# Attention softmax-sum reciprocals: direct DMA reshaping, one broadcast load, one more pool-added chunk, and a retimed schedule across the engines

A Trainium2 kernel in raw Bass, reviewed for correctness before it was run.

## The reference

~~~python
import numpy as np
import jax
import jax.numpy as jnp
def _softmax(x, axis=-1):
    return jax.nn.softmax(x, axis=axis)
def _gelu(x):
    return jax.nn.gelu(x, approximate=True)
def _silu(x):
    return jax.nn.silu(x)
def _sigmoid(x):
    return jax.nn.sigmoid(x)
def _layernorm(x, axis=-1, eps=1e-05):
    m = jnp.mean(x, axis=axis, keepdims=True)
    v = jnp.var(x, axis=axis, keepdims=True)
    return (x - m) / jnp.sqrt(v + eps)
def _scatter_add(tgt, idx, src, axis=0):
    return tgt.at[idx].add(src)
def _segment_sum(src, seg, n):
    return jax.ops.segment_sum(src, seg, n)
kernel_name = 'mk_prb_d1_jaxref_r4_046dae'
def setup_inputs(seed: int=0):
    np.random.seed(seed)
    _w = jnp.asarray
    def _L0_attn_setup():
        import jax, jax.numpy as jnp
        import numpy as np
        D_MODEL = 1024
        N_HEADS = 32
        HEAD_DIM = D_MODEL // N_HEADS
        CLIP_QKV = 8.0
        ALIBI_BIAS_MAX = 8.0
        LN_EPS = 1e-05
        def _alibi_slopes(n_heads: int, bias_max: float) -> jnp.ndarray:
            next_pow2 = 2 ** int(np.ceil(np.log2(n_heads)))
            m = np.arange(1, next_pow2 + 1, dtype=np.float32) * (bias_max / next_pow2)
            slopes = 1.0 / np.power(2.0, m)
            if next_pow2 != n_heads:
                slopes = np.concatenate([slopes[1::2], slopes[::2]])[:n_heads]
            return jnp.asarray(slopes)
        def _layer_norm(x, w, b):
            mu = jnp.mean(x, axis=-1, keepdims=True)
            var = jnp.mean(jnp.square(x - mu), axis=-1, keepdims=True)
            return (x - mu) * jax.lax.rsqrt(var + LN_EPS) * w + b
        key = jax.random.key(seed)
        ks = jax.random.split(key, 3)
        B, S = (1, 512)
        hidden_states = jax.random.normal(ks[0], (B, S, D_MODEL), dtype=jnp.float32)
        Wqkv = jax.random.normal(ks[1], (3 * D_MODEL, D_MODEL), dtype=jnp.float32) * 0.02
        Wout = jax.random.normal(ks[2], (D_MODEL, D_MODEL), dtype=jnp.float32) * 0.02
        return {'hidden_states': hidden_states, 'Wqkv': Wqkv, 'q_ln_w': jnp.ones((D_MODEL,), jnp.float32), 'q_ln_b': jnp.zeros((D_MODEL,), jnp.float32), 'k_ln_w': jnp.ones((D_MODEL,), jnp.float32), 'k_ln_b': jnp.zeros((D_MODEL,), jnp.float32), 'Wout': Wout}
    _L0_attn_in = _L0_attn_setup()
    def _L0_ffn_setup():
        import jax, jax.numpy as jnp
        import numpy as np
        def binarize_weight(W):
            alpha = jnp.mean(jnp.abs(W), axis=tuple(range(1, W.ndim)), keepdims=True)
            return alpha * jnp.sign(W)
        key = jax.random.key(seed)
        k1, k2, k3 = jax.random.split(key, 3)
        B, S, D_IN, D_OUT = (4, 512, 1024, 1024)
        x = jax.random.normal(k1, (B, S, D_IN), dtype=jnp.float32)
        weight_real = jax.random.normal(k2, (D_OUT, D_IN), dtype=jnp.float32)
        bias = jax.random.normal(k3, (D_OUT,), dtype=jnp.float32)
        return {'x': x, 'weight_real': weight_real, 'bias': bias}
    _L0_ffn_in = _L0_ffn_setup()
    _d = {'L0_attn_hidden_states': _L0_attn_in['hidden_states'], 'L0_attn_Wqkv': _L0_attn_in['Wqkv'], 'L0_attn_q_ln_w': _L0_attn_in['q_ln_w'], 'L0_attn_q_ln_b': _L0_attn_in['q_ln_b'], 'L0_attn_k_ln_w': _L0_attn_in['k_ln_w'], 'L0_attn_k_ln_b': _L0_attn_in['k_ln_b'], 'L0_attn_Wout': _L0_attn_in['Wout'], 'L0_ffn_weight_real': _L0_ffn_in['weight_real'], 'L0_ffn_bias': _L0_ffn_in['bias']}
    _x0 = _d['L0_attn_hidden_states']
    _d['L0_attn_hidden_states'] = jax.random.normal(jax.random.fold_in(jax.random.key(seed), 1), (2, 1024, 1024), dtype=_x0.dtype)
    del _x0
    return _d
def reference(L0_attn_hidden_states, L0_attn_Wqkv, L0_attn_q_ln_w, L0_attn_q_ln_b, L0_attn_k_ln_w, L0_attn_k_ln_b, L0_attn_Wout, L0_ffn_weight_real, L0_ffn_bias):
    def _L0_attn_ref(hidden_states, Wqkv, q_ln_w, q_ln_b, k_ln_w, k_ln_b, Wout):
        import jax, jax.numpy as jnp
        import numpy as np
        D_MODEL = 1024
        N_HEADS = 32
        HEAD_DIM = D_MODEL // N_HEADS
        CLIP_QKV = 8.0
        ALIBI_BIAS_MAX = 8.0
        LN_EPS = 1e-05
        def _alibi_slopes(n_heads: int, bias_max: float) -> jnp.ndarray:
            next_pow2 = 2 ** int(np.ceil(np.log2(n_heads)))
            m = np.arange(1, next_pow2 + 1, dtype=np.float32) * (bias_max / next_pow2)
            slopes = 1.0 / np.power(2.0, m)
            if next_pow2 != n_heads:
                slopes = np.concatenate([slopes[1::2], slopes[::2]])[:n_heads]
            return jnp.asarray(slopes)
        def _layer_norm(x, w, b):
            mu = jnp.mean(x, axis=-1, keepdims=True)
            var = jnp.mean(jnp.square(x - mu), axis=-1, keepdims=True)
            return (x - mu) * jax.lax.rsqrt(var + LN_EPS) * w + b
        B, S, _ = hidden_states.shape
        qkv = jnp.einsum('bsd,ed->bse', hidden_states, Wqkv)
        qkv = jnp.clip(qkv, -CLIP_QKV, CLIP_QKV)
        q, k, v = jnp.split(qkv, [D_MODEL, 2 * D_MODEL], axis=-1)
        q = _layer_norm(q, q_ln_w, q_ln_b)
        k = _layer_norm(k, k_ln_w, k_ln_b)
        q = q.reshape(B, S, N_HEADS, HEAD_DIM)
        k = k.reshape(B, S, N_HEADS, HEAD_DIM)
        v = v.reshape(B, S, N_HEADS, HEAD_DIM)
        scale = HEAD_DIM ** (-0.5)
        scores = jnp.einsum('bqhd,bkhd->bhqk', q, k) * scale
        slopes = _alibi_slopes(N_HEADS, ALIBI_BIAS_MAX)
        pos = jnp.arange(S)
        rel = (pos[None, :] - pos[:, None]).astype(jnp.float32)
        scores = scores + slopes[None, :, None, None] * rel[None, None]
        causal = pos[None, :] <= pos[:, None]
        scores = jnp.where(causal[None, None], scores, jnp.float32(-1e+30))
        probs = jax.nn.softmax(scores, axis=-1)
        out = jnp.einsum('bhqk,bkhd->bqhd', probs, v).reshape(B, S, D_MODEL)
        return jnp.einsum('bsd,ed->bse', out, Wout)
    def _L0_ffn_ref(x, weight_real, bias):
        import jax, jax.numpy as jnp
        import numpy as np
        def binarize_weight(W):
            alpha = jnp.mean(jnp.abs(W), axis=tuple(range(1, W.ndim)), keepdims=True)
            return alpha * jnp.sign(W)
        W = binarize_weight(weight_real)
        return jnp.einsum('bsi,oi->bso', x, W) + bias
    x = L0_attn_hidden_states
    xn = _layernorm(x, axis=-1)
    x = x + _L0_attn_ref(xn, L0_attn_Wqkv, L0_attn_q_ln_w, L0_attn_q_ln_b, L0_attn_k_ln_w, L0_attn_k_ln_b, L0_attn_Wout) + _L0_ffn_ref(xn, L0_ffn_weight_real, L0_ffn_bias)
    return x
_drawn_inputs = setup_inputs
def setup_inputs(seed=0):
    import zlib
    import numpy as np
    out = dict(_drawn_inputs(seed))
    spreads = {'L0_attn_q_ln_w': (1.0, 0.6),
     'L0_attn_q_ln_b': (0.0, 0.8),
     'L0_attn_k_ln_w': (1.0, 0.6),
     'L0_attn_k_ln_b': (0.0, 0.8)}
    factors = {'L0_attn_Wqkv': 8.0, 'L0_attn_Wout': 8.0}
    for name, (base, spread) in spreads.items():
        noise = np.random.default_rng([zlib.crc32(name.encode()), seed]).standard_normal(out[name].shape)
        drawn = base * np.exp(spread * noise) if base else spread * noise
        out[name] = jnp.asarray(drawn.astype(out[name].dtype))
    for name, factor in factors.items():
        out[name] = (out[name] * factor).astype(out[name].dtype)
    return out
~~~

## The kernel before

This version passed the check below.

Parts that the change does not touch are left out, as marked.

~~~python
from contextlib import ExitStack
import concourse.bass as bass
from concourse import mybir
F32, F16, BF16, U16 = mybir.dt.float32, mybir.dt.float16, mybir.dt.bfloat16, mybir.dt.uint16
ALU = mybir.AluOpType
ACT = mybir.ActivationFunctionType
AX = mybir.AxisListType.X
P = 128
BATCH, SEQ, DM = 2, 1024, 1024
HEADS, DH = 32, 32
TOK = BATCH * SEQ
NT = TOK // P
KT = DM // P
QT = SEQ // P
HALF = 512
LN_EPS = 1e-5
CLIP = 8.0
SX = 256.0
SW = 256.0
GH = 4
NG = HEADS // GH
GROUPS = BATCH * NG
RING = 2
def ready(n, ring=RING):
    return n + 1 + ring
def slot_free(n):
    return n + 1
def stored(j):
    return 16 * j + 16
def tile_loop(eng, step):
    step(0, 0, 0, first=True)
    with eng.Fori(0, NT // 2 - 1) as it:
        step(it * 2 + 1, 1, it)
        step(it * 2 + 2, 0, it + 1)
    step(NT - 1, 1, NT // 2 - 1)
def staggered_loop(eng, step):
    for t in range(2):
        step(t, t, 0, t)
    with eng.Fori(1, NT // 2 - 1) as it:
        for p in range(2):
            step(it * 2 + p, p, it, None)
    for t in range(NT - 2, NT):
        step(t, t % 2, t // 2, t)
def build_program(nc, x, wqkv_t, wout_t, wffn_t, ffn_bias, q_w, q_b, k_w, k_b,
                  ident_h, ident_b, mask_nat, mask_tr, q_fill, k_fill, k_extra, out):
    q_scr = nc.dram_tensor("q_scr", [HEADS, 2 * DH, TOK], F16, kind="Internal").ap()
    k_scr = nc.dram_tensor("k_scr", [HEADS, 2 * DH, TOK], F16, kind="Internal").ap()
    v_scr = nc.dram_tensor("v_scr", [NT, P, HEADS * DH], F32, kind="Internal").ap()
    s_scr = nc.dram_tensor("s_scr", [2 * GROUPS, GH, HALF], F32, kind="Internal").ap()
    r_scr = nc.dram_tensor("r_scr", [2 * GROUPS, GH, HALF], F32, kind="Internal").ap()
    base_scr = nc.dram_tensor("base_scr", [NT, P, DM], F32, kind="Internal").ap()
    ctx = ExitStack()
    with ctx:
        WORDS = 52864
        arena = ctx.enter_context(nc.sbuf_tensor("arena", [P, WORDS], F32))
        small = ctx.enter_context(nc.sbuf_tensor("small", [P, 288], F32))
        def f32(at, n):
            return arena[:, at:at + n]
        def f16(at, n):
            return arena[:, at:at + n // 2].bitcast(F16)
        at = 0
        idh = f16(at, P); at += P // 2
        idb = arena[:, at:at + P // 2].bitcast(BF16); at += P // 2
        mnat = arena[:, at:at + HALF // 2].bitcast(BF16); at += HALF // 2
        mtr = arena[:, at:at + P // 2].bitcast(BF16); at += P // 2
        ones = f32(at, P); at += P
        START = at
        at = START
        xnt = f16(at, KT * 2 * TOK).rearrange("p (t k s c) -> p t k s c", t=NT, k=KT, s=2)
        at += KT * TOK
        wsl = [f16(at + s * KT * DM, KT * 2 * DM).rearrange("p (k s n) -> p k s n", k=KT, s=2)
               for s in range(2)]; at += 2 * KT * DM
        wf = [f32(START + KT * TOK + KT * DM + j * DM, DM) for j in range(KT)]
        stage = [f32(at + s * HALF, HALF) for s in range(2)]; at += 2 * HALF
        asum = [f32(at, DM)]; at += DM
        xc = [f32(at + s * DM, DM) for s in range(2)]; at += 2 * DM
        u = [f32(at + s * DM, DM) for s in range(2)]; at += 2 * DM
# ... lines 78 to 96 left out
        STACKS = 3
# ... lines 98 to 100 left out
        PSLOTS = 4
        PW = GH * HALF
# ... lines 103 to 105 left out
        vg = [f32(at + s * DM, DM).rearrange("p (t j d) -> p t j d", t=QT, j=GH) for s in range(2)]; at += 2 * DM
        os_sb = [f32(at + s * DM, DM).rearrange("p (a q) -> p a q", a=2) for s in range(2)]; at += 2 * DM
        rb = [os_sb[s][:, 1, :] for s in range(2)]
        ot_at = [W1_AT + s * DM for s in range(12)] + [at + s * DM for s in range(2)]
        at += 2 * DM
        assert at <= W0_AT and W1_AT + 12 * DM <= stack_at[0]
        ot_at += [vst_at + s * DM for s in range(2)]
        ot = [f16(a, 2 * SEQ).rearrange("p (s t) -> p s t", s=2) for a in ot_at]
# ... lines 114 to 116 left out
        row_b = [f16(at + s * P // 2, P) for s in range(2)]; at += P
        rin = [f32(at + s * 16, 16) for s in range(2)]; at += 32
        rout = [f32(at + s * 16, 16) for s in range(2)]; at += 32
        ones_w = f32(at, DH); at += DH
        assert at <= WORDS, at
        basec = [f32(turn_at + s * DM, DM) for s in range(2)]
# ... lines 123 to 127 left out
        mv = [small[:, 24 + 2 * s:26 + 2 * s] for s in range(2)]
        var_eps = [small[:, 28 + s:29 + s] for s in range(2)]
        rs = [small[:, 30 + s:31 + s] for s in range(2)]
        nb = [small[:, 32 + s:33 + s] for s in range(2)]
        expo, eps_x, eps_qk, plus_sx, minus_sx = (small[:, c:c + 1] for c in range(44, 49))
        plain = [small[:, 49 + s:50 + s] for s in range(2)]
        minus = [small[:, 51 + s:52 + s] for s in range(2)]
        ps = ctx.enter_context(nc.psum_tensor("ps", [P, 8, HALF], F32))
        def banks(b, n):
            return ps[:, b:b + n, :].rearrange("p b n -> p (b n)")
        def bank16(b):
            return ps[:, b, :].bitcast(F16)
        def sem(name):
            return ctx.enter_context(nc.semaphore(name))
        const_ld = sem("const_ld")
        bc_ld = sem("bc_ld")
        bias_ld = sem("bias_ld")
        wf_ld = [sem(f"wf_ld{j}") for j in range(KT)]
        x_ld = [sem(f"x_ld{s}") for s in range(2)]
        w_ld = [sem(f"w_ld{s}") for s in range(2)]
        base_st = [sem(f"base_st{s}") for s in range(2)]
        t_st = [sem(f"t_st{s}") for s in range(2)]
        v_st = [sem(f"v_st{s}") for s in range(2)]
        v_ld = [sem(f"v_ld{s}") for s in range(2)]
        stack_ld = [sem(f"stack_ld{s}") for s in range(STACKS)]
        fill_ld = sem("fill_ld")
        rowa_ld = sem("rowa_ld")
        rowb_ld = sem("rowb_ld")
        s_st = sem("s_st")
        s_ld = sem("s_ld")
        r_st = sem("r_st")
        r_ld = sem("r_ld")
        base_ld = [sem(f"base_ld{s}") for s in range(2)]
        out_st = [sem(f"out_st{s}") for s in range(2)]
        setup = sem("setup")
        ones_set = sem("ones_set")
        alpha_set = sem("alpha_set")
        nb_part = sem("nb_part")
        w_hi = sem("w_hi")
        w_lo = sem("w_lo")
        sign_done = sem("sign_done")
        abs_done = sem("abs_done")
        asump_done = sem("asump_done")
        asumv_done = sem("asumv_done")
        alpha_sum = sem("alpha_sum")
        bn_part = sem("bn_part")
        stats = sem("stats")
        ve_done = sem("ve_done")
        pow_done = sem("pow_done")
        rstd_done = sem("rstd_done")
        xn_done = sem("xn_done")
        xh_done = sem("xh_done")
        xl_done = sem("xl_done")
        xt_done = sem("xt_done")
        xth_out = sem("xth_out")
        xtl_out = sem("xtl_out")
        mm_done = sem("mm_done")
# ... lines 185 to 203 left out
        oh_done = sem("oh_done")
        ol_done = sem("ol_done")
        xres_done = sem("xres_done")
        resid_done = sem("resid_done")
        c_done = sem("c_done")
        c_out = sem("c_out")
        w_src = [None, wqkv_t[:, 0:DM], wqkv_t[:, DM:2 * DM], wqkv_t[:, 2 * DM:3 * DM], wout_t]
        F, Q, K, V, WO = range(5)
        LNQ = {Q: "q", K: "k"}
        PIECES = []
        for j in range(GH):
            PIECES += [(j, [(0, 0, P, 0), (1, 0, 2 * P, P)]), (j, [(2, 0, 3 * P, 0)]), (j, [(3, 0, 4 * P, 0)])]
        NA = len(PIECES)
        for j in range(GH):
            PIECES += [(j, [(i, 0, HALF, 0)]) for i in range(4, QT)]
            PIECES += [(j, [(4, HALF, P, 0), (5, HALF, 2 * P, P)]), (j, [(6, HALF, 3 * P, 0)]),
                       (j, [(7, HALF, 4 * P, 0)])]
        ROWB, ROWA = 2, NA + 3
        ITEMS = len(PIECES) + 2
        RB = 3
        NATB, TRB, O_BANK, S_BANK = (4, 5, 6), (7, 0, 1), 2, 3
        CHUNKS = [(0, t) for t in range(QT // 2)] + [(1, t) for t in range(QT)]
        NC = len(CHUNKS)
        QB_END = (QT // 2 - 1, NC - 1)
        def span(c):
            qb, t = CHUNKS[c]
            at = max(0, P * t - HALF * qb)
            return qb, t, at, HALF - at
        NATS = [3, 4, 3, 2, 5, 5, 3, 4, 4, 4, 3, 2]
        assert sum(NATS) == ITEMS
        PV_AFTER = {(0, 3): [-2], (2, 1): [-1], (3, 0): [0], (4, 2): [1], (5, 2): [2], (6, 2): [3],
                    (7, 1): [4], (7, 3): [5], (8, 3): [6], (9, 3): [7, 8], (11, 0): [9]}
        def due(c, j):
            return sum(NATS[:c]) + NATS[c] * (j + 1) // GH
        ADDED = (1, 2, 4, 6)
        DIRECT = [qb == 0 or t not in ADDED for qb, t in CHUNKS]
        ADDS = len(ADDED) - 1
        def adds_for(k):
            n, c = k // NC, k % NC
            return 0 if DIRECT[c] else ADDS * n + max(1, ADDED.index(CHUNKS[c][1]))
        V_FIRST = NT - 4
        def use(s, pos):
            return ITEMS * s + pos - (1 if s or pos > ROWB else 0)
        def piece_at(pos):
            return PIECES[pos - (pos > ROWB) - (pos > ROWA)]
        def due_in_v(t, k):
            return (ITEMS * ((t - V_FIRST) * (KT - 1) + k + 1)) // ((NT - V_FIRST) * (KT - 1))
        def blk_no(n, qb):
            return 2 * n + qb
        def need(eng, s, v):
            if v > 0:
                eng.wait_ge(s, v)
        SCALE = float(DH) ** -0.5
        LOADS = 7
        def load_part(eng, n, part):
            b, h0, s = n // NG, n % NG * GH, n % STACKS
            toks = slice(b * SEQ, (b + 1) * SEQ)
            hq = q_scr[h0:h0 + GH, :, toks].rearrange("j r t -> r j t")
            hk = k_scr[h0:h0 + GH, :, toks].rearrange("j r t -> r j t")
            if part == 0:
                dst, src = ks[s][0:DH], hk[0:DH]
            elif part == 1:
                dst, src = ks[s][DH:3 * DH], hk
            elif part == 2:
                dst, src = ks[s][3 * DH:3 * DH + 3], k_extra[h0:h0 + GH].rearrange("j r t -> r j t")
            else:
                a, again = (part - 3) // 2, (part - 3) % 2
                cols = slice(a * HALF, (a + 1) * HALF)
                if again:
                    dst, src = qs[s][2 * DH:3 * DH, a], hq[0:DH, :, cols]
                else:
                    dst, src = qs[s][0:2 * DH, a], hq[:, :, cols]
            eng.dma_start(dst, src).then_inc(stack_ld[s], 16)
        def stack_loaded(n):
            return 16 * LOADS * (n // STACKS + 1)
        def load_vg(eng, n):
            b, g = n // NG, n % NG
            eng.dma_start(vg[n % 2].rearrange("p t j d -> p t (j d)"),
                          v_scr[b * QT:(b + 1) * QT, :, g * GH * DH:(g + 1) * GH * DH]
                          .rearrange("t p c -> p t c")).then_inc(v_ld[n % 2], 16)
        block = ctx.enter_context(nc.Block())
        @block.sync
        def _(sp):
# ... lines 287 to 289 left out
            def load_w(blk, t, p, j):
                sp.wait_ge(w_hi, slot_free(t + NT * (blk - 1)))
                sp.wait_ge(w_lo, slot_free(t + NT * (blk - 1)))
                sp.dma_start(stage[p], w_src[blk][bass.ds(j * P, P), p * HALF:(p + 1) * HALF])\
                  .then_inc(w_ld[p], 16)
            def store_base(t, p):
# ... lines 296 to 309 left out
            for dst, src in ((ln_w["q"], q_w), (ln_b["q"], q_b), (ln_w["k"], k_w), (ln_b["k"], k_b)):
                sp.dma_start(dst, src.partition_broadcast(P)).then_inc(bc_ld, 16)
            load_w(Q, 2, 0, 1)
            load_x(3, 1, 1)
            with sp.Fori(1, NT // 2 - 1) as j:
                load_w(Q, j * 2 + 1, 1, j)
                load_x(j * 2 + 2, 0, j + 1)
                store_base(j * 2 - 2, 0)
                load_w(Q, j * 2 + 2, 0, j + 1)
                load_x(j * 2 + 3, 1, j + 1)
                store_base(j * 2 - 1, 1)
            load_w(Q, NT - 1, 1, NT // 2 - 1)
            for t in range(NT - 4, NT):
                store_base(t, t % 2)
            for blk in (K, V):
                with sp.Fori(0, NT // 2) as j:
                    for p in range(2):
                        load_w(blk, j * 2 + p, p, j)
            def store_v(t, p):
                sp.wait_ge(mm_out, ready(t + NT * V))
                sp.dma_start(v_scr[bass.ds(t, 1), :, :].rearrange("o p n -> p (o n)"),
                             vst[p]).then_inc(v_st[p], 16)
            def row_a_in(n):
                sp.wait_ge(nat_out, use(n, ROWA) + 1 + RB)
                sp.dma_start(qs[n % STACKS][P - 1:P, 0], row_a[n % 2][0:16, :]).then_inc(rowa_ld, 16)
            def row_b_in(n):
                sp.wait_ge(nat_out, (use(n + 1, ROWB) if n < GROUPS - 1 else use(GROUPS, 0)) + 1 + RB)
                sp.dma_start(qs[n % STACKS][P - 1:P, 1], row_b[n % 2][0:16, :]).then_inc(rowb_ld, 16)
            def sums_out(m):
                sp.wait_ge(s_out, m + 1)
                sp.dma_start(s_scr[m], os_sb[m % 2][0:P:DH, 1, :]).then_inc(s_st, 16)
                sp.wait_ge(s_st, 16 * (m + 1))
                need(sp, rec_done, m - 1)
                sp.dma_start(rin[m % 2], s_scr[m].rearrange("j (a q) -> (j a) q", q=16)).then_inc(s_ld, 16)
            def recips_in(m):
                sp.wait_ge(rec_done, m + 1)
                sp.dma_start(r_scr[m].rearrange("j (a q) -> (j a) q", q=16), rout[m % 2]).then_inc(r_st, 16)
                sp.wait_ge(r_st, 16 * (m + 1))
                need(sp, on_done, m - 1)
                for j in range(GH):
                    sp.dma_start(rb[m % 2][j * DH:(j + 1) * DH, :], r_scr[m, j].partition_broadcast(DH))\
                      .then_inc(r_ld, 16)
            def load_base(t, p):
                need(sp, c_out, t - 1)
                sp.dma_start(basec[p], base_scr[t]).then_inc(base_ld[p], 16)
                sp.dma_start(xres[p], x[t * P:(t + 1) * P, :]).then_inc(base_ld[p], 16)
            def store_out(t, p):
                sp.wait_ge(c_out, t + 1)
                sp.dma_start(out[t * P:(t + 1) * P, :], outc[p]).then_inc(out_st[p], 16)
            for t in range(2):
                load_w(WO, t, t, 0)
            for s in range(2):
                sp.wait_ge(t_st[s], stored(NT))
            for s in range(STACKS):
                sp.dma_start(qs[s][3 * DH:P].rearrange("p a j t -> p (a j t)"), q_fill).then_inc(fill_ld, 16)
                sp.dma_start(ks[s][3 * DH:P].rearrange("p j t -> p (j t)"), k_fill).then_inc(fill_ld, 16)
            sp.wait_ge(fill_ld, 16 * 2 * STACKS)
            for n in range(STACKS):
                for part in range(LOADS):
                    load_part(sp, n, part)
            store_v(0, 0)
            for t in range(2, NT):
                load_w(WO, t, t % 2, t // 2)
                store_v(t - 1, 1 - t % 2)
            row_a_in(0)
            store_v(NT - 1, 1)
            sp.wait_ge(mm_done, NT * 4)
            for n in range(2):
                for s in range(2):
                    sp.wait_ge(v_st[s], stored(QT // 2))
                load_vg(sp, n)
            for n in range(GROUPS):
                row_b_in(n)
                if n > 0:
                    sums_out(blk_no(n - 1, 1))
                    recips_in(blk_no(n - 1, 1))
                if n < GROUPS - 1:
                    row_a_in(n + 1)
                sums_out(blk_no(n, 0))
                recips_in(blk_no(n, 0))
            sp.wait_ge(st_done, NC * GH * (GROUPS - 2))
            for t in range(2):
                load_base(t, t)
            sp.wait_ge(st_done, NC * GH * (GROUPS - 1))
            sp.dma_start(bias, ffn_bias.partition_broadcast(P)).then_inc(bias_ld, 16)
            sums_out(blk_no(GROUPS - 1, 1))
            recips_in(blk_no(GROUPS - 1, 1))
            for t in range(2, NT):
                load_base(t, t % 2)
# ... lines 399 to 404 left out
        def _(pool):
            for s in (rstd_done, lo_done):
                pool.sem_inc(s, RING)
            for col, value in ((expo, -0.5), (eps_x, LN_EPS), (eps_qk, LN_EPS * (SX * SW) ** 2),
                               (plus_sx, SX), (minus_sx, -SX)):
                nc.gpsimd.memset(col, value).then_inc(setup, 1)
            pool.wait_ge(setup, 5)
            def variance_plus(g, p, eps):
                pool.wait_ge(stats, ready(g))
                nc.gpsimd.tensor_tensor(var_eps[p], mv[p][:, 1:2], eps, ALU.add).then_inc(ve_done, 1)
                pool.wait_ge(ve_done, g + 1)
            def f_step(t, p):
                variance_plus(t, p, eps_x)
                nc.gpsimd.tensor_tensor(plain[p], var_eps[p], expo, ALU.pow).then_inc(pow_done, 1)
                pool.wait_ge(pow_done, t + 1)
                pool.wait_ge(xn_done, slot_free(t))
                nc.gpsimd.tensor_tensor(minus[p], plain[p], minus_sx, ALU.mult)
                nc.gpsimd.tensor_tensor(rs[p], plain[p], plus_sx, ALU.mult).then_inc(nb_part, 1)
                pool.wait_ge(nb_part, t + 1)
                nc.gpsimd.tensor_tensor(nb[p], mv[p][:, 0:1], minus[p], ALU.mult).then_inc(rstd_done, 1)
            for t in range(2):
                f_step(t, t)
            for j in range(1, KT // 2):
                pool.wait_ge(abs_done, j + 1)
                if j > 1:
                    pool.wait_ge(asump_done, j - 1)
                nc.gpsimd.tensor_tensor(asum[0], wf[0] if j == 1 else asum[0], wf[j], ALU.add)\
                  .then_inc(asump_done, 1)
            with pool.Fori(1, NT // 2) as i:
                for p in range(2):
                    f_step(i * 2 + p, p)
            for blk in (Q, K):
                def qk_step(t, p, j, first=False):
                    g, q = t + NT * blk, t + NT * (blk - 1)
                    variance_plus(g, p, eps_qk)
                    pool.wait_ge(u_done, slot_free(q))
                    nc.gpsimd.tensor_tensor(rs[p], var_eps[p], expo, ALU.pow).then_inc(rstd_done, 1)
                    pool.wait_ge(hi_done, ready(q))
                    nc.gpsimd.tensor_tensor(qhl[p][:, :, 1, :],
                                            u[p].rearrange("p (h d) -> p h d", h=HEADS),
                                            qhl[p][:, :, 0, :], ALU.subtract).then_inc(lo_done, 1)
                tile_loop(pool, qk_step)
            def o_norm(n, qb):
                m = blk_no(n, qb)
                pool.wait_ge(r_ld, 16 * GH * (m + 1))
                o = os_sb[m % 2][:, 0, :]
                nc.gpsimd.tensor_tensor(o, o, rb[m % 2], ALU.mult).then_inc(on_done, 1)
            def o_low(n, qb):
                m = blk_no(n, qb)
                pool.wait_ge(oh_done, m + 1)
                if (n, qb) == (0, 0):
                    for s in range(2):
                        pool.wait_ge(v_st[s], stored(NT // 2))
                part = [ot[n][:, s, qb * HALF:(qb + 1) * HALF] for s in range(2)]
                nc.gpsimd.tensor_tensor(part[1], os_sb[m % 2][:, 0, :], part[0], ALU.subtract).then_inc(ol_done, 1)
            def add_in(n, c):
                qb, t, at, w = span(c)
                k = n * NC + c
                pool.wait_ge(exp_done, GH * (k + 1))
                if t == ADDED[1]:
                    need(pool, pv_done, n * NC)
                need(pool, add_done, adds_for(k) - 1)
                former = p32[(k - 1) % PSLOTS] if t == ADDED[1] else acc[:, :, at:HALF]
                nc.gpsimd.tensor_tensor(acc[:, :, at:HALF], former, p32[k % PSLOTS][:, :, 0:w], ALU.add)\
                  .then_inc(add_done, 1)
            for n in range(GROUPS):
                for c in range(NC):
                    if not DIRECT[c] and CHUNKS[c][1] > ADDED[0]:
                        add_in(n, c)
                    if n > 0:
                        if c == 0:
                            o_norm(n - 1, 0)
                        if c == 3:
                            o_low(n - 1, 0)
                        if c == 5:
                            o_norm(n - 1, 1)
                        if c == 10:
                            o_low(n - 1, 1)
            for qb in range(2):
                o_norm(GROUPS - 1, qb)
                o_low(GROUPS - 1, qb)
            pool.wait_ge(bias_ld, 16)
            for t in range(NT):
                p = t % 2
                pool.wait_ge(base_ld[p], 32 * (t // 2 + 1))
                nc.gpsimd.tensor_tensor(basec[p], basec[p], xres[p], ALU.add).then_inc(xres_done, 1)
                pool.wait_ge(xres_done, t + 1)
                nc.gpsimd.tensor_tensor(basec[p], basec[p], bias, ALU.add).then_inc(resid_done, 1)
        @block.scalar
        def _(act):
            for s in (w_hi, xn_done, xh_done, xth_out, hi_done, qt_out):
                act.sem_inc(s, RING)
            for s in (*t_st, *v_st):
                act.sem_inc(s, 16)
            def split_hi(blk, t, p, j):
                act.wait_ge(w_ld[p], j * 16 + (16 * KT * (blk - 1) + 16))
                nc.scalar.activation(wsl[blk % 2][:, bass.ds(j, 1), 0, p * HALF:(p + 1) * HALF]
                                     .rearrange("p o n -> p (o n)"), stage[p], ACT.Copy, scale=SW)\
                  .then_inc(w_hi, 1)
            def xt_high(t, p):
                act.wait_ge(xt_done, ready(t))
                nc.scalar.activation(xnt[:, bass.ds(t, 1), :, 0, :].rearrange("p o k c -> p (o k) c"),
                                     bank16(4 + 2 * p).rearrange("p (k t) -> p k t", k=KT), ACT.Copy)\
                  .then_inc(xth_out, 1)
            def normalize_x(t, p, j):
# ... lines 510 to 572 left out
                w = span(c)[3]
                if j == 0:
                    need(act, pv_done, k - PSLOTS + 1)
                    need(act, add_done, adds_for(k - PSLOTS))
                act.wait_ge(st_done, x + 1)
                nc.scalar.activation(p32[k % PSLOTS][:, j, 0:w], ps[:, TRB[x % RB], 0:w],
                                     ACT.Exp, scale=SCALE).then_inc(exp_done, 1)
            def os_copy(n, qb):
                m = blk_no(n, qb)
                act.wait_ge(pv_done, n * NC + QB_END[qb] + 1)
                need(act, ol_done, m - 1)
                nc.scalar.activation(os_sb[m % 2][:, 0, :], ps[:, O_BANK, :], ACT.Copy).then_inc(o_out, 1)
                nc.scalar.activation(os_sb[m % 2][:, 1, :], ps[:, S_BANK, :], ACT.Copy).then_inc(s_out, 1)
            def o_high(n, qb):
                m = blk_no(n, qb)
                act.wait_ge(on_done, m + 1)
                if (n, qb) == (0, 0):
                    for s in range(2):
                        act.wait_ge(v_st[s], stored(NT // 2))
                nc.scalar.activation(ot[n][:, 0, qb * HALF:(qb + 1) * HALF], os_sb[m % 2][:, 0, :], ACT.Copy)\
                  .then_inc(oh_done, 1)
            act.wait_ge(mm_done, NT * 4)
            act.wait_ge(w_lo, ready(NT * 4 - 1))
            for n in range(GROUPS):
                for c in range(NC):
                    for j in range(GH):
                        exps(n, c, j)
                        if n > 0:
                            if (c, j) == (2, 0):
                                o_high(n - 1, 0)
                            if (c, j) == (2, 1):
                                os_copy(n - 1, 1)
                            if (c, j) == (9, 0):
                                o_high(n - 1, 1)
                            if (c, j) == (2, 3) and n < GROUPS - 1:
                                if n == 1:
                                    for s in range(2):
                                        act.wait_ge(v_st[s], stored(NT // 2))
                                load_vg(act, n + 1)
                            if j == 3 and 3 <= c < 3 + LOADS and n + 2 < GROUPS:
                                load_part(act, n + 2, c - 3)
                        if (c, j) == (6, 2):
                            os_copy(n, 0)
            o_high(GROUPS - 1, 0)
            os_copy(GROUPS - 1, 1)
            o_high(GROUPS - 1, 1)
        @block.vector
        def _(dve):
            for s in (w_lo, stats, xl_done, xtl_out, mm_out, u_done):
                dve.sem_inc(s, RING)
            dve.sem_inc(nat_out, RB)
            for s in base_st:
                dve.sem_inc(s, 16)
            nc.vector.memset(ones_w, SW).then_inc(ones_v, 1)
            nc.vector.memset(ones, 1.0).then_inc(ones_set, 1)
            def split_lo(blk, t, p, j):
                dve.wait_ge(w_hi, ready(t + NT * (blk - 1)))
                part = [wsl[blk % 2][:, bass.ds(j, 1), s, p * HALF:(p + 1) * HALF]
                        .rearrange("p o n -> p (o n)") for s in range(2)]
                nc.vector.scalar_tensor_tensor(part[1], stage[p], SW, part[0], ALU.mult, ALU.subtract)\
                  .then_inc(w_lo, 1)
            def statistics(g, p, between):
                for c in range(2):
                    ins = nc.vector.bn_stats(bst[p][:, 6 * c:6 * c + 6], xc[p][:, c * HALF:(c + 1) * HALF])
                ins.then_inc(bn_part, 1)
                dve.wait_ge(bn_part, g + 1)
# ... lines 639 to 717 left out
            def maxima(s, pos):
                j, parts = piece_at(pos)
                dve.wait_ge(nat_done, use(s, pos) + 1)
                for i, key, width, col in parts:
                    at = j * 4 + (i if i < 4 else 16 + i - 4 if key == 0 else 32 + i - 4)
                    tile = ps[:, NATB[use(s, pos) % RB], col:col + width]
                    if key + width == P * (i + 1):
                        ins = nc.vector.tensor_tensor_reduce(tile, tile, mnat[:, HALF - width:HALF], scale=-1.0,
                                                             scalar=3e38, op0=ALU.add, op1=ALU.min,
                                                             accum_out=negm[s % 2][:, at:at + 1])
# ... lines 728 to 739 left out
                if pos == ROWB:
                    if s > 0:
                        row_out(s - 1, use(s, ROWB), row_b, rowb_ld)
                elif pos == ROWA:
                    row_out(s, use(s, ROWA), row_a, rowa_ld)
                else:
                    maxima(s, pos)
                    if pos == ITEMS - 1:
                        both_halves(s)
            for t in range(NT):
                p, j = t % 2, t // 2
                if t >= V_FIRST:
                    for pos in range(due_in_v(t, -1), due_in_v(t, KT - 2)):
                        nat_item(0, pos)
                dve.wait_ge(v_st[p], stored(j))
                clipped(t + NT * V, p, vst)
                split_lo(WO, t, p, j)
            def recips(n, qb):
                m = blk_no(n, qb)
                dve.wait_ge(s_ld, 16 * (m + 1))
                need(dve, r_st, 16 * (m - 1))
                nc.vector.reciprocal(rout[m % 2], rin[m % 2]).then_inc(rec_done, 1)
            for n in range(GROUPS):
                for pos in range(ITEMS):
                    if n < GROUPS - 1:
                        nat_item(n + 1, pos)
                    elif pos == 0:
                        row_out(n, use(GROUPS, 0), row_b, rowb_ld)
                    if pos == 15 and n > 0:
                        recips(n - 1, 1)
                    if pos == 31:
                        recips(n, 0)
            def c_out_step(t, p):
                dve.wait_ge(c_done, t + 1)
                dve.wait_ge(resid_done, t + 1)
                need(dve, out_st[p], 16 * (t // 2))
                nc.vector.scalar_tensor_tensor(outc[p], banks(4 + 2 * p, 2), 1.0 / (SX * SW), basec[p],
                                               ALU.mult, ALU.add).then_inc(c_out, 1)
            recips(GROUPS - 1, 1)
            c_out_step(0, 0)
            for t in range(1, NT):
                c_out_step(t, t % 2)
        @block.tensor
        def _(pe):
            for s in (xt_done, qt_done):
                pe.sem_inc(s, RING)
            pe.wait_ge(const_ld, 16 * 4)
            def turn_x(t, p):
                pe.wait_ge(xl_done, ready(t))
                pe.wait_ge(xth_out, slot_free(t))
                pe.wait_ge(xtl_out, slot_free(t))
                for c, part in enumerate((xh[p], xl[p])):
                    for k in range(KT):
                        ins = nc.tensor.transpose(bank16(4 + 2 * p + c)[:, k * P:(k + 1) * P],
                                                  part[:, k * P:(k + 1) * P], idh)
                ins.then_inc(xt_done, 1)
            def product(dst, lhs, wparts, passes, between=None):
                order = [(a, b) for a in range(2) for b in range(2) if (a, b) in passes]
                for k in range(KT):
                    for a, b in order:
                        for c in range(2):
                            ins = nc.tensor.matmul(dst[c], lhs(k, a),
                                                   wparts[:, k, b, c * HALF:(c + 1) * HALF],
                                                   start=(k == 0 and (a, b) == order[0]),
                                                   stop=(k == KT - 1 and (a, b) == order[-1]))
                    if between and k < KT - 1:
                        between(k)
                return ins
            THREE = ((0, 0), (0, 1), (1, 0))
            TWO = ((0, 0), (1, 0))
# ... lines 810 to 825 left out
            for c in range(2):
                for s in range(2):
                    ins = nc.tensor.matmul(ps[:, 2 + c, :], ones, asum[s][:, c * HALF:(c + 1) * HALF],
                                           start=(s == 0), stop=(s == 1))
            ins.then_inc(alpha_sum, 1)
# ... lines 831 to 899 left out
            def scores(n, c, j):
                x = (n * NC + c) * GH + j
                qb, t, at, w = span(c)
                q, k = qs[n % STACKS], ks[n % STACKS]
                q0 = qb * HALF + at
                need(pe, exp_done, x - RB + 1)
                dst = ps[:, TRB[x % RB], 0:w]
# ... lines 907 to 912 left out
            def with_v(k):
# ... lines 914 to 922 left out
                def dst(bank, j, at):
                    return ps[j * DH:(j + 1) * DH, bank, at:HALF]
                for j in range(GH):
                    ins = nc.tensor.matmul(dst(O_BANK, j, at), v[:, t, j, :], p[:, j, 0:w], start=first, stop=last)
                if first:
                    need(pe, s_out, blk_no(n, qb))
                if DIRECT[c]:
                    for j in range(GH):
                        ins = nc.tensor.matmul(dst(S_BANK, j, at), ones_w, p[:, j, 0:w],
                                               start=first, stop=last and qb == 0)
                if last and qb == 1:
                    pe.wait_ge(add_done, ADDS * (n + 1))
                    for j in range(GH):
# ... lines 936 to 938 left out
            pe.wait_ge(ones_v, 1)
            for n in range(GROUPS):
                pe.wait_ge(rowa_ld, 16 * (n + 1))
                for c in range(NC):
                    if c == QB_END[0] + 1:
                        pe.wait_ge(rowb_ld, 16 * (n + 1))
                    for j in range(GH):
                        scores(n, c, j)
                        if n < GROUPS - 1:
                            for pos in range(due(c, j - 1), due(c, j)):
                                nat_item(n + 1, pos)
                        elif (c, j) == (0, 0):
                            row_b_turn(n, use(GROUPS, 0))
                        for late in PV_AFTER.get((c, j), []):
                            if n > 0 or late >= 0:
                                with_v(n * NC + late)
            def out_product(t):
# ... lines 956 to 959 left out
                product([ps[:, 4 + 2 * (t % 2) + c, :] for c in range(2)],
                        lambda k, a: ot[b * NG + k][:, a, i * P:(i + 1) * P],
                        wo, THREE).then_inc(c_done, 1)
            pe.wait_ge(nat_out, use(GROUPS, 0) + 1 + RB)
            out_product(0)
            for k in range(GROUPS * NC - 2, GROUPS * NC):
                with_v(k)
            pe.wait_ge(exp_done, GROUPS * NC * GH)
            for t in range(1, NT):
                out_product(t)
_INS = ["L0_attn_hidden_states", "L0_attn_Wqkv", "L0_attn_Wout", "L0_ffn_weight_real", "L0_ffn_bias",
        "L0_attn_q_ln_w", "L0_attn_q_ln_b", "L0_attn_k_ln_w", "L0_attn_k_ln_b"]
def _constants():
# ... lines 973 to 975 left out
    nat = np.where(later, -1e30, 0.0)
    q_fill = np.zeros((DH, GH * SEQ), np.float16)
    q_fill[0:3] = 1.0
    k_fill = np.zeros((DH, GH * SEQ), np.float16)
    k_fill[DH - 1] = 1.0
    slopes = 1.0 / np.power(2.0, np.arange(1, HEADS + 1, dtype=np.float32) * (8.0 / HEADS))
    rest = slopes[:, None].astype(np.float64) * (np.arange(SEQ) - SEQ // 2)[None, :] * np.sqrt(float(DH))
    k_extra = np.zeros((HEADS, 3, SEQ), np.float16)
    for r in range(3):
        k_extra[:, r] = rest.astype(np.float16)
        rest = rest - k_extra[:, r].astype(np.float64)
    def bf(v):
        return (v.astype(np.float32).view(np.uint32) >> 16).astype(np.uint16)
    return {"ident_h": eye.astype(np.float16), "ident_b": bf(eye), "mask_nat": bf(np.concatenate([np.zeros((P, HALF - P)), nat], axis=1)),
            "mask_tr": bf(nat.T.copy()), "q_fill": q_fill, "k_fill": k_fill, "k_extra": k_extra}
def kernel(**inputs):
# ... lines 992 to 1007 left out
    args = [nc.dram_tensor(f"in_{n}", v.shape, mybir.dt.from_np(v.dtype), kind="ExternalInput").ap()
            for n, v in arrays.items()]
    out = nc.dram_tensor("out_dram", (TOK, DM), F32, kind="ExternalOutput").ap()
# ... lines 1011 to 1014 left out
~~~

## The change

The change shortens the path from the softmax row sums to the normalised attention output. The sums now go from `os_sb` straight into the `[128, 16]` layout `rin` without a DRAM bounce, and one broadcast DMA fills `rb` where four did before. A further key chunk (t = 3) of the second query half is summed on the pool engine, so the tensor engine skips its ones-matmul. `NATS`, `PV_AFTER` and the places of `o_norm`, `o_low`, `o_high`, `os_copy` and `recips` are retimed to keep all engines busy.

~~~diff
--- before.py
+++ after.py
@@ -45,9 +45,8 @@
                   ident_h, ident_b, mask_nat, mask_tr, q_fill, k_fill, k_extra, out):
     q_scr = nc.dram_tensor("q_scr", [HEADS, 2 * DH, TOK], F16, kind="Internal").ap()
     k_scr = nc.dram_tensor("k_scr", [HEADS, 2 * DH, TOK], F16, kind="Internal").ap()
     v_scr = nc.dram_tensor("v_scr", [NT, P, HEADS * DH], F32, kind="Internal").ap()
-    s_scr = nc.dram_tensor("s_scr", [2 * GROUPS, GH, HALF], F32, kind="Internal").ap()
     r_scr = nc.dram_tensor("r_scr", [2 * GROUPS, GH, HALF], F32, kind="Internal").ap()
     base_scr = nc.dram_tensor("base_scr", [NT, P, DM], F32, kind="Internal").ap()
     ctx = ExitStack()
     with ctx:
@@ -152,9 +151,8 @@
         stack_ld = [sem(f"stack_ld{s}") for s in range(STACKS)]
         fill_ld = sem("fill_ld")
         rowa_ld = sem("rowa_ld")
         rowb_ld = sem("rowb_ld")
-        s_st = sem("s_st")
         s_ld = sem("s_ld")
         r_st = sem("r_st")
         r_ld = sem("r_ld")
         base_ld = [sem(f"base_ld{s}") for s in range(2)]
@@ -228,15 +226,15 @@
         def span(c):
             qb, t = CHUNKS[c]
             at = max(0, P * t - HALF * qb)
             return qb, t, at, HALF - at
-        NATS = [3, 4, 3, 2, 5, 5, 3, 4, 4, 4, 3, 2]
+        NATS = [3, 4, 3, 3, 3, 4, 4, 5, 3, 4, 4, 2]
         assert sum(NATS) == ITEMS
-        PV_AFTER = {(0, 3): [-2], (2, 1): [-1], (3, 0): [0], (4, 2): [1], (5, 2): [2], (6, 2): [3],
-                    (7, 1): [4], (7, 3): [5], (8, 3): [6], (9, 3): [7, 8], (11, 0): [9]}
+        PV_AFTER = {(0, 2): [-2], (2, 0): [-1], (2, 3): [0], (4, 2): [1], (5, 2): [2], (6, 2): [3],
+                    (7, 1): [4, 5], (8, 2): [6], (9, 1): [7], (10, 0): [8], (11, 0): [9]}
         def due(c, j):
             return sum(NATS[:c]) + NATS[c] * (j + 1) // GH
-        ADDED = (1, 2, 4, 6)
+        ADDED = (1, 2, 3, 4, 6)
         DIRECT = [qb == 0 or t not in ADDED for qb, t in CHUNKS]
         ADDS = len(ADDED) - 1
         def adds_for(k):
             n, c = k // NC, k % NC
@@ -336,20 +334,16 @@
                 sp.wait_ge(nat_out, (use(n + 1, ROWB) if n < GROUPS - 1 else use(GROUPS, 0)) + 1 + RB)
                 sp.dma_start(qs[n % STACKS][P - 1:P, 1], row_b[n % 2][0:16, :]).then_inc(rowb_ld, 16)
             def sums_out(m):
                 sp.wait_ge(s_out, m + 1)
-                sp.dma_start(s_scr[m], os_sb[m % 2][0:P:DH, 1, :]).then_inc(s_st, 16)
-                sp.wait_ge(s_st, 16 * (m + 1))
                 need(sp, rec_done, m - 1)
-                sp.dma_start(rin[m % 2], s_scr[m].rearrange("j (a q) -> (j a) q", q=16)).then_inc(s_ld, 16)
+                sp.dma_start(rin[m % 2], os_sb[m % 2][0:P:DH, 1, :]).then_inc(s_ld, 16)
             def recips_in(m):
                 sp.wait_ge(rec_done, m + 1)
                 sp.dma_start(r_scr[m].rearrange("j (a q) -> (j a) q", q=16), rout[m % 2]).then_inc(r_st, 16)
                 sp.wait_ge(r_st, 16 * (m + 1))
                 need(sp, on_done, m - 1)
-                for j in range(GH):
-                    sp.dma_start(rb[m % 2][j * DH:(j + 1) * DH, :], r_scr[m, j].partition_broadcast(DH))\
-                      .then_inc(r_ld, 16)
+                sp.dma_start(rb[m % 2], r_scr[m].unsqueeze(1).broadcast_to([GH, DH, HALF])).then_inc(r_ld, 16)
             def load_base(t, p):
                 need(sp, c_out, t - 1)
                 sp.dma_start(basec[p], base_scr[t]).then_inc(base_ld[p], 16)
                 sp.dma_start(xres[p], x[t * P:(t + 1) * P, :]).then_inc(base_ld[p], 16)
@@ -445,9 +439,9 @@
                                             qhl[p][:, :, 0, :], ALU.subtract).then_inc(lo_done, 1)
                 tile_loop(pool, qk_step)
             def o_norm(n, qb):
                 m = blk_no(n, qb)
-                pool.wait_ge(r_ld, 16 * GH * (m + 1))
+                pool.wait_ge(r_ld, 16 * (m + 1))
                 o = os_sb[m % 2][:, 0, :]
                 nc.gpsimd.tensor_tensor(o, o, rb[m % 2], ALU.mult).then_inc(on_done, 1)
             def o_low(n, qb):
                 m = blk_no(n, qb)
@@ -471,15 +465,15 @@
                 for c in range(NC):
                     if not DIRECT[c] and CHUNKS[c][1] > ADDED[0]:
                         add_in(n, c)
                     if n > 0:
-                        if c == 0:
+                        if c == 3:
                             o_norm(n - 1, 0)
-                        if c == 3:
+                        if c == 5:
                             o_low(n - 1, 0)
                         if c == 5:
                             o_norm(n - 1, 1)
-                        if c == 10:
+                        if c == 9:
                             o_low(n - 1, 1)
             for qb in range(2):
                 o_norm(GROUPS - 1, qb)
                 o_low(GROUPS - 1, qb)
@@ -597,13 +591,13 @@
                 for c in range(NC):
                     for j in range(GH):
                         exps(n, c, j)
                         if n > 0:
+                            if (c, j) == (4, 1):
+                                o_high(n - 1, 0)
                             if (c, j) == (2, 0):
-                                o_high(n - 1, 0)
-                            if (c, j) == (2, 1):
                                 os_copy(n - 1, 1)
-                            if (c, j) == (9, 0):
+                            if (c, j) == (6, 3):
                                 o_high(n - 1, 1)
                             if (c, j) == (2, 3) and n < GROUPS - 1:
                                 if n == 1:
                                     for s in range(2):
@@ -764,11 +758,11 @@
                     if n < GROUPS - 1:
                         nat_item(n + 1, pos)
                     elif pos == 0:
                         row_out(n, use(GROUPS, 0), row_b, rowb_ld)
-                    if pos == 15 and n > 0:
+                    if pos == 12 and n > 0:
                         recips(n - 1, 1)
-                    if pos == 31:
+                    if pos == 33:
                         recips(n, 0)
             def c_out_step(t, p):
                 dve.wait_ge(c_done, t + 1)
                 dve.wait_ge(resid_done, t + 1)
~~~

## The check

The check is the build for the chip, then a run in the instruction-level simulator with its race detector on. The run must end, and the outputs must be finite and agree with the reference within bounds. The ways it can end:

A. it passes
B. a data race: two accesses to the same memory (SBUF, PSUM or DRAM) that nothing orders, a PSUM bank conflict among them
C. a semaphore race: a wait that different increments can meet, or an increment or clear that is not ordered with a wait and can change what the wait sees
D. deadlock or hang: instructions wait on each other for ever, whether the build finds the cycle, the simulator stops, or the run times out
E. NaN or inf turns up in an output or on the way
F. wrong values: finite, but they differ from the reference by more than the check allows
G. a read of memory that was never written or still holds another tile's data, or an access out of bounds
H. the build refuses the kernel: no space, an operand or instruction that the hardware rules do not allow, or a check of the builder such as low-precision accumulation
I. the chip stops the program with an error

## The review, before the run

**Reshaping DMAs (least trusted).**
- `sp.dma_start(rin[m % 2], os_sb[m % 2][0:P:DH, 1, :])` moves [4, 512] into [128, 16], 2048 elements each. Flat order puts sum (j, 16a+q) at partition 32j+a, as the old `"j (a q) -> (j a) q"` did.
- Unequal shapes between SBUF operands have a precedent: `row_a_in` copies [16, 128] into [1, 4, 512]. The partition step of 32 on the source was also there before.
- `r_scr[m].unsqueeze(1).broadcast_to([GH, DH, HALF])` is [4, 32, 512] into [128, 512]. Row 32j+d receives `r_scr[m, j]`, as before.
- Neither DMA has an exact precedent. If the builder splits the 128 destination partitions into 4×32, a later dimension steps partitions. The Trainium skill's DMA page says the chip mis-addresses such a pattern although it builds. A simulator with flat addressing would be right.

**Ordering of these buffers.**
- The sums read ends before `rb` overwrites the same bytes: `s_ld` → `recips` → `rec_done` → `recips_in`. Dropping `s_st` loses nothing.
- `rin` reuse is held by `need(sp, rec_done, m - 1)` and `rout` by `r_st`.
- `rb` reuse is held by `need(sp, on_done, m - 1)`. `os_copy(m)` waits `ol_done >= m - 1`, and `o_norm(m-2)` precedes `o_low(m-2)` on pool.
- On ACT, `o_high(n-1,0)` at (4,1) precedes `os_copy(n,0)` at (6,2). `o_high(n-1,1)` at (6,3) precedes the next group's `os_copy(n,1)` at (2,0).

**Semaphore counts.**
- `r_ld` now gets 16 per block, and the wait is `16 * (m + 1)`.
- `os_copy(n-1,1)` now precedes `o_high(n-1,0)`, so the `r_ld` increment of block 2n-1 is no longer ordered after the wait for block 2n-2.
- The old version had the same relation between blocks 2n and 2n-1 and passed. All these DMAs come from SP.
- `s_ld` has one DMA in flight, because `recips_in(m)` waits `rec_done >= m + 1` before the next.

**ADDED with five entries.**
- `ADDS` = 4, and pool adds at c = 6, 7, 8, 10, four per group. This matches `ADDS * (n + 1)` in the last `with_v`.
- `adds_for` at c = 5, 6, 7, 8, 10 gives 1, 1, 2, 3, 4 above 4n. c = 6 still reads slot k-1, which is t = 1.
- Chunk 7's slot is reused at c = 11, where ACT waits for 4n+2. c = 8 and c = 10 are reused at (n+1, 0) and (n+1, 2), with waits for 4n+3 and 4n+4.
- t = 3 has `at` = 0 and full width, so the sum is complete. S_BANK still starts at t = 0, and its last direct chunk is t = 7.
- `acc` is rewritten only after `pv_done >= n * NC`.

**PE and ACT progress.**
- `NATS` sums to 42, and `PV_AFTER` runs -2 to 9 in order.
- `exps(c,0)` needs `with_v(c-4)`. For c = 4..11 these sit at (2,3), (4,2), (5,2), (6,2), (7,1), (7,1), (8,2), (9,1). The next group's first four need (10,0), (11,0), (0,2), (2,0). Each precedes the scores of that chunk.
- `scores` needs only the exp three items back, so no cycle arises.
- `os_copy(n-1,1)` meets `with_v(-1)` at PE (2,0), which needs only the earlier group's exponentials and adds.
- `with_v(4)` at (7,1) waits for `os_copy(n,0)` at (6,2), whose `with_v(3)` is at PE (6,2).

**DVE, SP and pool progress.**
- `recips(n-1,1)` at pos 12 (PE (3,3)) needs `row_b_in` at pos 2 and `os_copy` at (2,0), both earlier.
- `recips(n,0)` at pos 33 (PE (9,1)) needs `row_a_in` at pos 15 and `os_copy(n,0)`.
- Pool `o_low(n-1,0)` at c = 5 needs `o_high` at (4,1), which needs `o_norm` at c = 3. `o_low(n-1,1)` at c = 9 needs `o_high` at (6,3).
- The tail order is unchanged and closes: `o_high(15,0)`, `os_copy(15,1)`, then `recips(15,1)`.

**Numerics.** One more fp32 add replaces a PSUM accumulation, which is harmless.

Chances: A 72, B 4, C 6, D 4, E 1, F 4, G 1, H 7, I 1.

Forecast: A.

## The result

The version failed with a semaphore race.

~~~text
SemaphoreRace: SP (I-365) increments semaphore 131:r_ld from 16 to 32 and is not ordered after Pool (I-938)'s wait for it >= 16, which can be met by SP (I-357) (incremented it to 16) and also by this update: on hardware the wait may pass after either.
~~~

## The repair

A later version passed the same check. Against the failing version:

~~~diff
--- before.py
+++ after.py
@@ -148,19 +148,19 @@
         t_st = [sem(f"t_st{s}") for s in range(2)]
         v_st = [sem(f"v_st{s}") for s in range(2)]
         v_ld = [sem(f"v_ld{s}") for s in range(2)]
         stack_ld = [sem(f"stack_ld{s}") for s in range(STACKS)]
         fill_ld = sem("fill_ld")
         rowa_ld = sem("rowa_ld")
         rowb_ld = sem("rowb_ld")
         s_ld = sem("s_ld")
         r_st = sem("r_st")
-        r_ld = sem("r_ld")
+        r_ld = [sem(f"r_ld{s}") for s in range(2)]
         base_ld = [sem(f"base_ld{s}") for s in range(2)]
         out_st = [sem(f"out_st{s}") for s in range(2)]
         setup = sem("setup")
         ones_set = sem("ones_set")
         alpha_set = sem("alpha_set")
         nb_part = sem("nb_part")
         w_hi = sem("w_hi")
         w_lo = sem("w_lo")
         sign_done = sem("sign_done")
@@ -336,19 +336,20 @@
             def sums_out(m):
                 sp.wait_ge(s_out, m + 1)
                 need(sp, rec_done, m - 1)
                 sp.dma_start(rin[m % 2], os_sb[m % 2][0:P:DH, 1, :]).then_inc(s_ld, 16)
             def recips_in(m):
                 sp.wait_ge(rec_done, m + 1)
                 sp.dma_start(r_scr[m].rearrange("j (a q) -> (j a) q", q=16), rout[m % 2]).then_inc(r_st, 16)
                 sp.wait_ge(r_st, 16 * (m + 1))
                 need(sp, on_done, m - 1)
-                sp.dma_start(rb[m % 2], r_scr[m].unsqueeze(1).broadcast_to([GH, DH, HALF])).then_inc(r_ld, 16)
+                sp.dma_start(rb[m % 2], r_scr[m].unsqueeze(1).broadcast_to([GH, DH, HALF]))\
+                  .then_inc(r_ld[m % 2], 16)
             def load_base(t, p):
                 need(sp, c_out, t - 1)
                 sp.dma_start(basec[p], base_scr[t]).then_inc(base_ld[p], 16)
                 sp.dma_start(xres[p], x[t * P:(t + 1) * P, :]).then_inc(base_ld[p], 16)
             def store_out(t, p):
                 sp.wait_ge(c_out, t + 1)
                 sp.dma_start(out[t * P:(t + 1) * P, :], outc[p]).then_inc(out_st[p], 16)
             for t in range(2):
                 load_w(WO, t, t, 0)
@@ -434,19 +435,19 @@
                     pool.wait_ge(u_done, slot_free(q))
                     nc.gpsimd.tensor_tensor(rs[p], var_eps[p], expo, ALU.pow).then_inc(rstd_done, 1)
                     pool.wait_ge(hi_done, ready(q))
                     nc.gpsimd.tensor_tensor(qhl[p][:, :, 1, :],
                                             u[p].rearrange("p (h d) -> p h d", h=HEADS),
                                             qhl[p][:, :, 0, :], ALU.subtract).then_inc(lo_done, 1)
                 tile_loop(pool, qk_step)
             def o_norm(n, qb):
                 m = blk_no(n, qb)
-                pool.wait_ge(r_ld, 16 * (m + 1))
+                pool.wait_ge(r_ld[m % 2], 16 * (m // 2 + 1))
                 o = os_sb[m % 2][:, 0, :]
                 nc.gpsimd.tensor_tensor(o, o, rb[m % 2], ALU.mult).then_inc(on_done, 1)
             def o_low(n, qb):
                 m = blk_no(n, qb)
                 pool.wait_ge(oh_done, m + 1)
                 if (n, qb) == (0, 0):
                     for s in range(2):
                         pool.wait_ge(v_st[s], stored(NT // 2))
                 part = [ot[n][:, s, qb * HALF:(qb + 1) * HALF] for s in range(2)]
~~~

## Why

**The fault.** `r_ld` is one semaphore for every block of `recips_in(m)`. Each block now adds 16 with `sp.dma_start(rb[m % 2], r_scr[m].unsqueeze(1).broadcast_to([GH, DH, HALF])).then_inc(r_ld, 16)`. Pool waits for it in `o_norm` with `pool.wait_ge(r_ld, 16 * (m + 1))`.

In the message, the wait for 16 is block 0's, in `o_norm(0, 0)`. The update from 16 to 32 is block 1's load. Nothing makes the second come after the first.

**How the order was lost.** In the passing version ACT ran `o_high(n - 1, 0)` at `(2, 0)` and `os_copy(n - 1, 1)` at `(2, 1)`. For n = 1 the chain was:

1. Pool's wait in `o_norm(0, 0)`, then its multiply, which increments `on_done`.
2. ACT's `act.wait_ge(on_done, m + 1)` in `o_high(0, 0)`.
3. ACT's `os_copy(0, 1)`, which raises `s_out` to 2.
4. SP's `sp.wait_ge(s_out, m + 1)` in `sums_out(1)`, then `recips_in(1)`.

The change moves `o_high(n - 1, 0)` to `(4, 1)` and `os_copy(n - 1, 1)` to `(2, 0)`. ACT can then raise `s_out` to 2 without having seen `on_done`.

The other routes do not replace the chain:

- `need(sp, on_done, m - 1)` with m = 1 is `need(sp, on_done, 0)`, and `need` emits nothing unless `v > 0`.
- `need(act, ol_done, m - 1)` in `os_copy(0, 1)` is empty for the same reason.
- `recips(n - 1, 1)` sits at DVE position 12, whose item the tensor engine issues at (3, 3). There `scores` needs the exponentials only up to (3, 0), ahead of ACT's new `o_high` at (4, 1).
- No SP line printed waits on `r_ld`.

For later odd m, `need` asks for `on_done >= m - 1`. That covers block m - 2 and not block m - 1.

**The repair.** `r_ld` becomes one semaphore per parity, incremented as `r_ld[m % 2]` and awaited as `16 * (m // 2 + 1)`. Two increments of one semaphore are now two blocks apart.

Before block m's load, the unchanged `need(sp, on_done, m - 1)` waits until the multiply of block m - 2 is done, and that multiply follows its own wait. For m = 2 this means `on_done >= 1`, so `o_norm(0, 0)` has passed. The counts agree: 16 for m = 0 and 1, 32 for m = 2 and 3.

This cures the ambiguity and does not merely silence the check, because block 1 can no longer raise the counter that block 0's wait reads. Every line of the repair serves this.

**What has nothing to do with it.** The repair leaves alone the direct `rin` load, `ADDED`, `NATS`, `PV_AFTER` and the new positions of `o_norm`, `o_low` and `recips`, and that version passed. One DMA in place of four sets the message's numbers to 16 and 32; whether it also removes an order is not settled, and four loads in the new sequence were not run. Moving `o_norm(n - 1, 0)` from c = 0 to c = 3 changes no order on Pool, which has no add before c = 6. Putting `o_high(n - 1, 0)` back before `os_copy(n - 1, 1)` should restore the old chain; not run.

**Not settled.** The printed lines also show no chain from Pool's wait for block 2n - 1 to SP's load for block 2n in the old version. The old version passed all the same. Either the left-out lines or the checker's rules explain that. Whether the failing version held further races behind the first report is not known.

## On a chip

Harm was not seen. The Trainium skill's DMA page says that when two DMAs in flight share a semaphore, early increments of the later one can satisfy the wait for the earlier one, with stale partitions observed on trn2. Here the two loads are likely not in flight together. By the code, block 1's load follows another row-sum load, a reciprocal and an `r_st` round trip on the same queue, and the page says that an engine's increment lands only after its earlier writes; no chip run is shown.

## The review in hindsight

The review named the cause and chose another letter. It wrote that "the `r_ld` increment of block 2n-1 is no longer ordered after the wait for block 2n-2", which is the tool's message with n = 1, and still gave C only 6.

Two sentences dismissed it. "The old version had the same relation between blocks 2n and 2n-1 and passed" argues from a neighbouring pair without showing what orders that pair. For m = 2 `need(sp, on_done, m - 1)` is a real wait, though it covers block 0's multiply and not block 1's. For m = 1 it is `need(sp, on_done, 0)`, which `if v > 0` turns into nothing.

"All these DMAs come from SP" orders their issue. It does not order the second increment after Pool's wait on the first. Writing out every wait SP passes before `recips_in(1)` would have shown none that depends on `o_norm(0, 0)`.

The checks of the new DMAs, the five-entry `ADDED` and the progress of the engines reached conclusions the passing repair bears out. The least trust went to the reshaping DMAs, which passed the check unchanged in the repair; the review's doubt about them on a chip was not tested.

## What to carry to other kernels

When instructions on one engine are reordered, list the cross-engine orders that their old sequence carried, including those for semaphores that neither instruction touches. For a counter shared by successive DMAs, show that no later increment can also meet the wait on the previous count, for example because each increment comes after that wait, and evaluate guards such as `need(..., m - 1)` at the first trips, where they may emit nothing. A common issuing engine does not supply that order. One semaphore per buffer slot, with reuse gated by the consumer's done count, made it explicit here.
